# A change to a kernel

A Trainium2 kernel in raw Bass. Each change is traced through the code before it is run; then its result is given, and at the end why.

## The inputs

From the reference program:

~~~python
kernel_name = 'mk_conv_attn_hybrid_d2_conv_nchw96_f8f633'
~~~

The reference program's inputs, by name, type and shape:

~~~text
x: float32 [8, 96, 64, 64]
L0_conv_ln1_g: float32 [96]
L0_conv_ln1_b: float32 [96]
L0_conv_skip_scale: float32 [96]
L0_conv_ln2_g: float32 [96]
L0_conv_ln2_b: float32 [96]
L0_conv_skip_scale2: float32 [96]
L0_conv_in_proj_w: float32 [384, 96]
L0_conv_conv2d_w: float32 [192, 1, 3, 3]
L0_conv_conv2d_b: float32 [192]
L0_conv_x_proj_w: float32 [4, 38, 192]
L0_conv_dt_projs_w: float32 [4, 192, 6]
L0_conv_dt_projs_b: float32 [4, 192]
L0_conv_A_logs: float32 [768, 16]
L0_conv_Ds: float32 [768]
L0_conv_out_norm_g: float32 [192]
L0_conv_out_norm_b: float32 [192]
L0_conv_out_proj_w: float32 [96, 192]
L0_conv_cab_w1: float32 [32, 96, 3, 3]
L0_conv_cab_b1: float32 [32]
L0_conv_cab_w2: float32 [96, 32, 3, 3]
L0_conv_cab_b2: float32 [96]
L0_conv_ca_w1: float32 [3, 96, 1, 1]
L0_conv_ca_b1: float32 [3]
L0_conv_ca_w2: float32 [96, 3, 1, 1]
L0_conv_ca_b2: float32 [96]
L1_attn_Wqkv: float32 [96, 288]
L1_attn_bqkv: float32 [288]
L1_attn_Wff: float32 [96, 96]
L1_attn_bff: float32 [96]
L1_ffn_W1: float32 [384, 96]
L1_ffn_b1: float32 [384]
L1_ffn_W2: float32 [96, 384]
L1_ffn_b2: float32 [96]
~~~

## The kernel

This version passes the check below. Parts that the changes do not touch are left out, as marked.

~~~python
import concourse.bass as bass
import numpy as np
from concourse import mybir
from contextlib import ExitStack
from itertools import accumulate
F32 = mybir.dt.float32
BF16 = mybir.dt.bfloat16
F16 = mybir.dt.float16
F8 = mybir.dt.float8e5
ALU = mybir.AluOpType
ACT = mybir.ActivationFunctionType
AX_X = mybir.AxisListType.X
NB, C, H, W = 8, 96, 64, 64
L = H * W
DI = 2 * C
DA = 128
DR = DI - DA
NS = 16
RANK = 6
XR3 = 3 * (RANK + 2 * NS)
NDIR = 4
DT0, C_ROW, XROWS = 2 * NS, 4 * NS, 6 * NS
PIECE = DT0 + 2 * RANK
LATE = 16
GROUPS = 32
# ... lines 26 to 31 left out
CH = 512
NCH = L // CH
RPC = CH // W
# ... lines 35 to 41 left out
SLOTS = 2
# ... lines 43 to 49 left out
BY_DVE, BY_POOL, TURNED = "dbt"
# ... lines 51 to 55 left out
TRING = 2
# ... lines 57 to 89 left out
def build(nc, x, weights, phase_weights, setup_weights, out, gate_dram, gn_dram):
# ... lines 91 to 94 left out
    x3_col, post_col = pcols["w_x3"][0], pcols["cab1"][0]
# ... lines 96 to 125 left out
    def big(name, slot, parts=128):
# ... lines 127 to 135 left out
    def phase_col(t, name, p=128):
        first, shape = pcols[name]
        first -= post_col if first >= post_col else x3_col if first >= x3_col else 0
# ... lines 139 to 148 left out
    x_tok = at("x_tok", [128, GROUPS, C], F32, B2 + 1536)
    tok_stats = at("tok_stats", [128, GROUPS, 6], F32, C0 + 512)
    tok = {n: at("tok_" + n, [128, GROUPS], F32, C0 + 512 + 768 + 128 * i)
# ... lines 152 to 160 left out
    w_xp = at("w_xp", [128, 5, 128], F32, C0 + 512 + 25088)
    conv_diag = at("conv_diag", [128, PE_TAPS, 128], F32, C0 + 512 + 20480)
    rest = at("rest", [PIECE, SLOTS, CH], F32, C0 + 512)
    ua = big("ua", 0)
    ur = big("ur", KB16)
    parts = at("parts", [XR3, NDIR, L], BF16, 2 * KB16)
    HALF = KB16 // 2
    conv_acc = at("conv_acc", [128, SC], F32, 5 * KB16)
    conv_tap = at("conv_tap", [128, 2, CH], F32, 5 * KB16 + SC * 4)
    ur_rows = at("ur_rows", [128, L // 2], F32, 2 * KB16 + HALF)
    ur_cols = at("ur_cols", [DR, W, HH], F32, 3 * KB16 + HALF)
    xf_nat = big("xf_nat", B0, XROWS)
    xf_col = [at(f"xf_col{i}", [XROWS, L // 2], F32, o) for i, o in enumerate((C0 + 512 + 12288, 5 * KB16 + HALF))]
    hi, mid, low = ([at(f"{n}{i}", [PIECE, L], BF16, o) for i, o in enumerate(where)]
                    for n, where in (("hi", (B1, 4 * KB16)), ("mid", (B1 + HALF, 4 * KB16 + HALF)),
                                     ("low", (C0 + 512 + 4096, 5 * KB16))))
# ... lines 177 to 200 left out
    cpad = at("cpad", [C, H + 2, W], F32, B0)
    hs = at("hs", [C, H + 2, W], F32, B1)
# ... lines 203 to 206 left out
    post_w = at("post_w", [128, n_pcols - post_col], F32, C0 + 512 + 20480)
# ... lines 208 to 212 left out
    kv = at("kv", [128, GROUPS, 2 * C], F32, B0)
# ... lines 214 to 217 left out
    KB1 = CH * 2
    h16 = at("h16", [128, 2, MT, CH], F16, B0)
    h16b = at("h16b", [128, 2, MT, CH], F16, B0 + 6 * KB1)
    h8 = at("h8", [128, 2, MT, CH], F8, B0 + 12 * KB1)
    y16 = at("y16", [C, 2, CH], F16, B0 + 15 * KB1)
    y16b = at("y16b", [C, 2, CH], F16, B0 + 17 * KB1)
    q1 = at("q1", [C, 2, CH], F8, B0 + 19 * KB1)
    setup = at("setup", [128, n_scols], F32, 0)
    dt_r = at("dt_r", [XR3, 8, 128], F32, KB16)
    w_x3_sb = at("w_x3_sb", [128, post_col - x3_col], F32, 2 * KB16)
    w_x3_up = at("w_x3_up", [128, post_col - x3_col], F32, 3 * KB16)
    with ExitStack() as ctx:
        ps2 = [ctx.enter_context(nc.psum_tensor(f"ps{i}", [128, SC], F32)) for i in range(4)]
        ps = [[t[:, s * CH:(s + 1) * CH] for s in range(SLOTS)] for t in ps2]
        setup_names = """w_loaded setup_act setup_dve setup_pool""".split()
        prep_names = """w_in_loaded x_turned gn_scaled gn_ready ln1_unit unit_turned ln1_ready pads_zero xi_mm xi_out mix_mm xr_out za_mm za_out zr_out halo_mm
        gn_stored gates_ready gate_r_stored gate_a_stored conv_mm conv_taps u_ready conv_r conv_p conv_sum ur_ready
        ur_in ur_cols_in xp_mm xp_hi xp_out xp_rest xp_mid xp_low parts_zero bc_stored parts_in pre_mm delta_made delta_ready du_ready b_mm decayed dbu_ready
# ... lines 236 to 246 left out
        S = {n: ctx.enter_context(nc.semaphore(n)) for n in names}
# ... lines 248 to 250 left out
        def load_tok(sp, b, tok_in):
            for g in range(GROUPS):
                sp.dma_start(x_tok[:, g, :], xt[b * GROUPS + g]).then_inc(tok_in, 16)
# ... lines 254 to 263 left out
        def token_moments(dve):
            dve.wait_ge(S["tok_parts"], NCH)
            even, odd = tok_stats[:, :, 1], tok_stats[:, :, 4]
            dve.tensor_tensor(tok["apart"][:, :], even, odd, ALU.subtract).then_inc(S["tok_dve"], 1)
# ... lines 268 to 277 left out
        def group_mean(pe):
            pe.wait_ge(S["tok_dve"], 5)
            pe.matmul(gn_bank[:, 0:GROUPS], col("ones_di"), tok["mean"][:, :], start=True, stop=True)\
              .then_inc(S["tok_mean_mm"], 1)
        def group_second(dve):
            dve.wait_ge(S["tok_mean_mm"], 1)
            dve.tensor_scalar(tok["gmean"][:, :], gn_bank[:, 0:GROUPS], DI / 128, None, ALU.mult).then_inc(S["tok_dve"], 1)
            dve.wait_ge(S["tok_dve"], 7)
            dve.tensor_tensor(tok["off"][:, :], tok["mean"][:, :], tok["gmean"][:, :], ALU.subtract).then_inc(S["tok_dve"], 1)
# ... lines 287 to 290 left out
        def group_var(pe):
            pe.wait_ge(S["tok_dve"], 10)
            pe.matmul(gn_bank[:, GROUPS:2 * GROUPS], col("ones_di"), tok["second"][:, :], start=True, stop=True)\
              .then_inc(S["tok_var_mm"], 1)
        def group_root(act):
            act.wait_ge(S["tok_var_mm"], 1)
            act.activation(tok["scale"][:, :], gn_bank[:, GROUPS:2 * GROUPS], ACT.Ln, bias=col("eps"), scale=DI / 128)\
# ... lines 298 to 318 left out
               .then_inc(S["tok_dve"], 1)
        with nc.Block() as block:
            @block.sync
            def _(sp):
                sp.dma_start(wt[:, :], weights).then_inc(S["w_loaded"], 16)
# ... lines 324 to 344 stand in the diff
                group_second(dve)
                group_shift(dve)
                token_affine(dve)
                nc.vector.tensor_copy(conv_w[:, :], scol(setup, "conv_w"))
                low, up = col("ident")[:, 0:DR], col("ident")[:, DR:128]
                nc.vector.tensor_tensor(fold_w[:, 0:DR], low, up, ALU.add)
                nc.vector.tensor_tensor(fold_w[:, DR:128], low, up, ALU.add)
                for half in range(2):
                    nc.vector.tensor_copy(sel[:, :, half * 128:half * 128 + 128],
                                          scol(setup, "sel", XR3)[:, half, :].unsqueeze(2).broadcast_to([XR3, NS, 128]))
                src = scol(setup, "dt_w", XR3)
                nc.vector.tensor_copy(dt_w[:, 0, :, :], src).then_inc(S["setup_dve"], 1)
                dve.wait_ge(S["setup_dve"], 1)
                nc.vector.tensor_tensor(dt_r[:, :, :], src, dt_w[:, 0, :, :], ALU.subtract).then_inc(S["setup_dve"], 1)
# ... lines 359 to 361 left out
                nc.vector.tensor_tensor(dt_w[:, 2, :, :], dt_r[:, :, :], dt_w[:, 1, :, :], ALU.subtract)
# ... lines 363 to 372 left out
                nc.vector.tensor_copy(b2_q[:, :], b2_q8[:, :])
                dve.wait_ge(S["setup_act"], 1)
                nc.vector.tensor_scalar(a_neg[:, :, :], a_neg[:, :, :], -1.0, None, ALU.mult)
                dve.wait_ge(S["setup_pool"], 1)
                w3, w3_up = phase_col(w_x3_sb, "w_x3"), phase_col(w_x3_up, "w_x3")
# ... lines 378 to 384 stand in the diff
                                last = nc.vector.tensor_copy(w_xp[lo_p:hi_p, i, to:to + count],
                                                             from_[lo_p:hi_p, st, src, first:first + count])
# ... lines 387 to 393 stand in the diff
            def _(pool):
                pool.memset(w_xp[:, :, :], 0.0).then_inc(S["setup_pool"], 1)
        with nc.Block() as block:
            @block.sync
            def _(sp):
# ... lines 399 to 402 left out
        def sl(j):
            return slice(j * CH, (j + 1) * CH)
        def rows(j, by=0):
            return slice(j * RPC + by, j * RPC + by + RPC)
        def rc(ap):
            return ap.rearrange("p (r w) -> p r w", w=W)
# ... lines 409 to 416 left out
        def ln_sum(pe, j, src, ready, bank, freed, done):
            pe.wait_ge(ready, j + 1)
            wait_free(pe, freed, j)
            pe.matmul(bank[0:C, :], col("ones_c", C), src[0:C, sl(j)], start=True, stop=True).then_inc(done, 1)
        def ln_center(dve, j, src, bank, mean_mm, cen, centered):
            dve.wait_ge(mean_mm, j + 1)
            dve.tensor_tensor(cen[:, sl(j)], src[0:C, sl(j)], bank[0:C, :], ALU.subtract).then_inc(centered, 1)
# ... lines 424 to 426 left out
        def ln_root(act, j, bank, var_mm, root, logged, done, p=C):
# ... lines 428 to 434 left out
        def prep_a(img):
            bank = dict(zip(("turn0", "turn1", "unit0", "unit1", "za", "halo", "xi", "mix"), sum(ps, [])))
            with nc.Block() as block:
                @block.sync
                def _(sp):
                    for to, from_, count in ((0, 0, 128 + DR), (128 + DR, 384, DR), (128 + 2 * DR, 128, DR),
                                             (128 + 3 * DR, 256, 128)):
                        sp.dma_start(w_in_sb[:, to:to + count], phase_weights[:, from_:from_ + count])\
                          .then_inc(S["w_in_loaded"], 16)
                    sp.dma_start(w_xp[:, :, :].rearrange("p i c -> p (i c)"), xp_dram).then_inc(S["w_in_loaded"], 16)
# ... lines 445 to 454 left out
                def _(act):
# ... lines 456 to 466 left out
                    def z_out(j):
                        act.wait_ge(S["za_mm"], j + 1)
                        act.copy(gate_a[:, sl(j)], bank["za"]).then_inc(S["za_out"], 1)
                        act.wait_ge(S["mix_mm"], j + 1)
                        p = slice(DR, 128) if j < NCH // 2 else slice(0, DR)
                        act.copy(gate_r[p, sl(j % (NCH // 2))], bank["mix"][p, :]).then_inc(S["zr_out"], 1)
                    staggered((1, unit), (3, affine), (5, z_out))
                @block.vector
                def _(dve):
# ... lines 476 to 489 left out
                    def x_out(j):
# ... lines 491 to 493 left out
                        dve.tensor_copy(pad_a[:, rows(j, 1), 1:W + 1], rc(bank["xi"])).then_inc(S["xi_out"], 1)
                        dve.wait_ge(S["mix_mm"], j + 1)
                        p = slice(0, DR) if j < NCH // 2 else slice(DR, 128)
                        dve.tensor_copy(pad_r[p, rows(j % (NCH // 2), 1), 1:W + 1], rc(bank["mix"][p, :]))\
                           .then_inc(S["xr_out"], 1)
                        if j == NCH // 2:
                            dve.wait_ge(S["halo_mm"], 1)
                            dve.tensor_copy(pad_r[DR:128, 0, 1:W + 1], bank["halo"][DR:128, 0:W])
                            dve.tensor_copy(pad_r[0:DR, HH + 1, 1:W + 1], bank["halo"][0:DR, W:2 * W])
                    staggered((0, normalise), (4, x_out))
                @block.tensor
                def _(pe):
# ... lines 506 to 519 left out
                    def in_proj(j):
# ... lines 521 to 523 left out
                        low, up = w_in[:, 128:256], w_in[:, 128 + DR:256 + DR]
# ... lines 525 to 529 left out
                        pe.matmul(bank["mix"], low if j < NCH // 2 else up, cen1[:, sl(j)], start=True, stop=True)\
                          .then_inc(S["mix_mm"], 1)
                        if j == NCH // 2:
                            pe.matmul(bank["halo"][:, 0:W], up, cen1[:, j * CH - W:j * CH], start=True, stop=True)
                            pe.matmul(bank["halo"][:, W:2 * W], low, cen1[:, j * CH:j * CH + W], start=True, stop=True)\
# ... lines 535 to 539 left out
        def to_parts(eng, o, p, g, piece):
            return eng.dma_start(parts[(3 * o + p) * NS:(3 * o + p + 1) * NS, 2 * g, :],
                                 piece[o][NS * g:NS * g + NS, :])
        def to_parts_dt(eng, o, p, g, piece):
            return eng.dma_start(parts[6 * NS + p * RANK:6 * NS + (p + 1) * RANK, 2 * g + o, :],
                                 piece[o][DT0 + RANK * g:DT0 + RANK * g + RANK, :])
        def to_rows(eng, o, part, g, kind):
            row = NS * g if kind == 0 else C_ROW + NS * g
            if o == 0:
# ... lines 549 to 554 stand in the diff
            def conv_bank(i):
                return conv_ring[i % len(conv_ring)]
            with nc.Block() as block:
                @block.sync
                def _(sp):
# ... lines 560 to 566 left out
                    half_of = ur[DR:128, :].rearrange("p (w h) -> p w h", h=H)
                    sp.dma_start(half_of[:, :, 0:HH], ur_cols[:, :, :]).then_inc(S["ur_cols_in"], 16)
                    sp.dma_start(ur[0:DR, 0:L // 2], ur_rows[0:DR, :]).then_inc(S["ur_in"], 16)
                    sp.dma_start(ur[0:DR, L // 2:L], ur_rows[DR:128, :]).then_inc(S["ur_in"], 16)
                    sp.wait_ge(S["gates_ready"], NCH)
                    sp.dma_start(gate_dram[0:DA, L // 2:L], gate_a[:, L // 2:L]).then_inc(S["gate_a_stored"], 16)
                    sp.wait_ge(S["xp_hi"], NCH)
                    for g in range(2):
                        to_parts(sp, 0, 0, g, hi).then_inc(S["parts_in"], 16)
                        to_parts_dt(sp, 0, 0, g, hi).then_inc(S["parts_in"], 16)
                    sp.wait_ge(S["xp_out"], NCH)
                    for g in range(2):
                        for kind in range(2):
                            to_rows(sp, 0, 0, g, kind).then_inc(S["bc_stored"], 16)
                    sp.wait_ge(S["xp_mid"], NCH)
                    for g in range(2):
                        to_parts(sp, 0, 1, g, mid).then_inc(S["parts_in"], 16)
                        to_parts_dt(sp, 0, 1, g, mid).then_inc(S["parts_in"], 16)
                    sp.wait_ge(S["xp_low"], NCH)
# ... lines 586 to 597 stand in the diff
                    def tap_times(t):
                        tap = pad_r[:, t // 3:t // 3 + POOL_ROWS, t % 3:t % 3 + W]
                        pool.tensor_scalar(rc(conv_tap[:, t % 2, :] if t else conv_acc[:, 0:CH]), tap,
                                           col("conv_wr")[:, t:t + 1], None, ALU.mult).then_inc(S["conv_p"], 1)
                    tap_times(0)
                    tap_times(1)
                    for t in range(1, 9):
                        if t > 1:
                            pool.wait_ge(S["conv_sum"], t - 1)
                        if t < 8:
                            tap_times(t + 1)
# ... lines 609 to 619 stand in the diff
                        wait_free(pe, S["u_ready"], i, len(conv_ring))
                        for s in range(SLOTS):
                            j = i * SLOTS + s
                            for t in range(PE_TAPS):
                                mm = pe.matmul(conv_bank(i)[:, s * CH:(s + 1) * CH], conv_diag[:, t, :],
                                               pad_a[:, rows(j, t // 3), t % 3:t % 3 + W],
                                               start=(t == 0), stop=(t == PE_TAPS - 1))
                        mm.then_inc(S["conv_mm"], 1)
                    def project_a(i):
                        o, j = divmod(i, NCH)
                        if i >= 2 * SLOTS:
                            pe.wait_ge(S["xp_rest"], i - 2 * SLOTS + 1)
                            pe.wait_ge(S["xp_out"], i - 2 * SLOTS + 1)
                        out_ = xp_bank[i % (2 * SLOTS)]
                        if o == 0:
# ... lines 635 to 652 stand in the diff
                    pe.wait_ge(S["ur_ready"], 2)
                    for i in range(2 * SLOTS):
                        project_r(i)
                    for i in range(2 * SLOTS, 2 * NCH):
                        project_a(i)
                        project_r(i)
                @block.scalar
                def _(act):
                    def u_out(i):
                        act.wait_ge(S["conv_taps"], (9 - PE_TAPS) * (i + 1))
                        act.activation(ua[:, i * SC:(i + 1) * SC], conv_bank(i)[:, :], ACT.Silu,
# ... lines 664 to 669 left out
                    def ur_out(src, first, count):
                        bias = col("conv_b", 128, 1)
                        act.activation(ur_rows[:, first * W:(first + count) * W], src, ACT.Silu, bias=bias)
                        turned = ur_cols[:, :, :].rearrange("p w h -> p h w")[:, first:first + count, :]
                        act.activation(turned, rc(src[0:DR, :]), ACT.Silu, bias=bias[0:DR, :])
                        here = ur[DR:128, :].rearrange("p (w h) -> p h w", h=H)[:, HH + first:HH + first + count, :]
                        return act.activation(here, rc(src[DR:128, :]), ACT.Silu, bias=bias[DR:128, :])
# ... lines 677 to 689 left out
                    gates(NCH - 1)
                    u_out(3)
                    def take(i):
                        o, j = divmod(i, NCH)
# ... lines 694 to 711 stand in the diff
                        if before:
                            acc, first, last = rc(conv_acc[:, CH:SC]), POOL_ROWS, POOL_ROWS + OWN_ROWS
                        else:
                            acc, first, last = rc(ps2[2][:, :]), POOL_ROWS + OWN_ROWS, HH
                        tap = pad_r[:, first + t // 3:last + t // 3, t % 3:t % 3 + W]
                        weight = col("conv_wr")[:, t:t + 1]
                        if t == 0:
                            dve.tensor_scalar(acc, tap, weight, None, ALU.mult).then_inc(S["conv_r"], 1)
                        else:
                            dve.wait_ge(S["conv_r"], before + t)
                            dve.scalar_tensor_tensor(acc, tap, weight, acc, ALU.mult, ALU.add)\
                               .then_inc(S["conv_r"], 1)
                    def a_taps(i):
                        acc = rc(conv_bank(i)[:, :])
                        for k, t in enumerate(range(PE_TAPS, 9)):
                            first = i * SLOTS * RPC + t // 3
                            tap = pad_a[:, first:first + SLOTS * RPC, t % 3:t % 3 + W]
# ... lines 729 to 743 left out
                    a_taps(3)
                    def remainder(i):
                        o, j = divmod(i, NCH)
                        dve.wait_ge(S["xp_hi"], i + 1)
# ... lines 748 to 760 stand in the diff
                        if i > 0:
                            lowest(i - 1)
        def scan():
            pb, pc, py = ps2[0:2], ps2[2], ps2[3]
            def chunk_at(T, c):
                return c if T < 3 else NSC - 1 - c
            def span(first, n):
                return slice(first, first + n)
            def chunk(t, T, at):
                if T % 3 == 1:
                    return t[:, :].rearrange("p (h w) -> p w h", w=W)[:, span(at * (SC // H), SC // H), :]
                return t[:, span(at * SC, SC)]
            def like(t, T):
                return t.rearrange("p (w h) -> p w h", h=H) if T % 3 == 1 else t
            def part_cols(at, k, q, own=slice(0, XR3)):
                return parts[own, k, span(at * SC + q * CH, CH)]
# ... lines 777 to 803 left out
            with nc.Block() as block:
                @block.sync
                def _(sp):
# ... lines 807 to 815 left out
                    def steps(T, c, previous, following):
                        g = c + T * NSC
                        at = chunk_at(T, c)
                        if T == 0 and following[0] == 1:
                            sp.wait_ge(S["bc_stored"], 12 * 16)
# ... lines 821 to 830 left out
                    def late(i):
                        if i < 4:
                            to_rows(sp, 1, 1, i // 2, i % 2).then_inc(S["bc_stored"], 16)
                        else:
                            p = (i - 4) // 4
                            which = to_parts if i % 2 == 0 else to_parts_dt
                            which(sp, 1, p, i // 2 % 2, (hi, mid, low)[p]).then_inc(S["parts_in"], 16)
                    def spread_b(T, at, g, n):
# ... lines 839 to 844 stand in the diff
                @block.tensor
                def _(pe):
                    pe.sem_inc(S["summed"], CREDIT)
                    def spread(T, at, bank, n):
                        first = (0, 128, 64)[T % 3]
                        own = slice(0, 3 * NS) if T == 0 else slice(0, XR3)
                        for q in range(2):
                            mm = pe.matmul(bank[:, q * CH:(q + 1) * CH], sel[own, n, first:first + 128],
                                           part_cols(at, 2 * (T // 3), q, own), start=True, stop=True)
                        return mm
                    def pre_dt(T, at):
                        ways = [(2 * (T // 3) + T % 3,) * 2] if T % 3 < 2 else \
                            [(2 * (T // 3) + h, 4 + 2 * (T // 3) + h) for h in range(2)]
                        own = slice(6 * NS, XR3) if T == 0 else slice(0, XR3)
                        for q in range(2):
                            for i, (k, w) in enumerate(ways):
                                for p in range(3):
                                    mm = pe.matmul(pc[:, q * CH:(q + 1) * CH], dt_w[own, p, w, :],
# ... lines 863 to 865 left out
                    def turn_b(T, at, g):
                        pe.wait_ge(S["delta_ready"], g + 1)
                        own = slice(0, 3 * NS) if T == 0 else slice(0, XR3)
                        first, count = orders(T)[0] * 128, len(orders(T))
                        for j in range(BLOCKS):
                            block_cols = parts[own, 2 * (T // 3), span(at * SC + j * 128, 128)]
                            to = 16 * j
                            for few in TURNS[T % 3]:
                                states = sel[own, few, first:first + 128 * count:128]
                                columns = len(range(NS)[few]) * count
                                out_ = pc[:, to:to + columns].rearrange("p (i o) -> p i o", o=count)
                                mm = pe.matmul(out_, block_cols, states, start=True, stop=True)
# ... lines 878 to 885 left out
                    def turn_back(g, n):
                        pe.wait_ge(S["dbut_made"], so_far(TURNED, g, n))
                        src = dbu_t[so_far(TURNED, g, n) % TRING]
                        for j in range(BLOCKS):
                            mm = pe.transpose(pb[n % 2][:, j * 128:(j + 1) * 128], src[:, j, :], col("ident"))
                        mm.then_inc(S["turned"], 1)
                    def add_up(g, n):
# ... lines 893 to 898 left out
                        for q in range(2):
                            mm = pe.matmul(py[:, q * CH:(q + 1) * CH], col("ident"),
                                           state[:, slot(g, n), q * CH:(q + 1) * CH],
                                           start=(n == 0), stop=(n == NS - 1))
                        mm.then_inc(S["summed"], 1)
                    def add_y(T, at):
                        old = (ua, None, ur, ya, None, yr)[T]
                        for q in range(2):
                            o = py[:, q * CH:(q + 1) * CH]
                            if T % 3 == 1:
                                by_col = ya[:, :].rearrange("p (h w) -> p w h", w=W)[:, rows(2 * at + q), :]
                                pe.matmul(rc(o), col("ident"), by_col, start=False, stop=False)
# ... lines 911 to 913 left out
                    def steps(T, c, previous, following):
                        g = c + T * NSC
                        at = chunk_at(T, c)
                        for n in range(NS):
# ... lines 918 to 931 left out
                                turn_b(0, 0, 0)
                            if g == 0 and n == 1:
                                turn_du(0)
                            if n == PRE_AT and following:
                                next_at = chunk_at(*following)
# ... lines 937 to 942 stand in the diff
                            if n == DUT_AT and following:
                                turn_du(g + 1)
                    pre_dt(0, 0)
                    each_chunk(steps)
                    for n in range(SUMS_AT[0][0], NS):
                        add_up(6 * NSC - 1, n)
                @block.scalar
                def _(act):
                    for q in ("carried", "y_taken"):
                        act.sem_inc(S[q], CREDIT)
                    def take_y(T, at, g):
                        if g == 0:
                            act.wait_ge(S["parts_in"], 24 * 16)
                            act.wait_ge(S["bc_stored"], 12 * 16)
                        act.wait_ge(S["summed"], (g + 1) * NS + CREDIT)
                        if T == 5:
                            act.copy(y5[0:DR, span(at * SC, SC)], py[0:DR, :])
                            by_row = y5[DR:128, :].rearrange("p (h w) -> p h w", w=W)
                            last = act.copy(by_row[:, :, span(at * (SC // H), SC // H)],
                                            py[DR:128, :].rearrange("p (w h) -> p h w", h=H))
                        else:
                            last = act.copy(chunk(yr if T == 2 else ya, T, at), like(py[:, :], T))
                        last.then_inc(S["y_taken"], 1)
                    def carry_on(T, g, n):
                        last = SC - 1 if T < 3 else 0
                        act.wait_ge(S["scanned"], g * NS + n + 1 + CREDIT)
                        act.copy(carry[:, n:n + 1], state[:, slot(g, n), last:last + 1]).then_inc(S["carried"], 1)
# ... lines 970 to 975 left out
                    def delta_out(g):
                        act.wait_ge(S["du_ready"], g + 1)
                        act.wait_ge(S["decayed"], max(g - 1, 0) * NS)
                        act.copy(delta[:, g % 2, :], pc[:, :]).then_inc(S["delta_ready"], 1)
                    def b_out(T, g):
                        count = turned_columns(T)
                        act.wait_ge(S["bt_mm"], g + 1)
                        act.copy(b_t[:, g % 2, :, 0:count],
                                 pc[:, 0:16 * BLOCKS].rearrange("p (j i) -> p j i", i=16)[:, :, 0:count])\
                           .then_inc(S["bt_out"], 1)
                    def du_out(g):
# ... lines 987 to 989 left out
                        act.copy(du_t[:, :, :], pc[:, :].rearrange("p (j d) -> p j d", d=128))\
                           .then_inc(S["dut_out"], 1)
                    def times_b(T, g, n, half):
                        turn = so_far(TURNED, g, n)
                        if half == 0:
# ... lines 995 to 1000 left out
                        for j in range(half * BLOCKS // 2, (half + 1) * BLOCKS // 2):
                            for o in range(count):
                                i = turned_states(T).index(n) * count + o
                                part = slice(o * wide, (o + 1) * wide)
                                last = act.activation(dbu_t[turn % TRING][:, j, part], du_t[:, j, part], ACT.Copy,
                                                      scale=b_t[:, g % 2, j, i:i + 1])
                        if half == 1:
                            last.then_inc(S["dbut_made"], 1)
                    def turned_products(T, g, at_step, ahead):
                        for n, halves in TURN_AT[T % 3].items():
                            for half, when in enumerate(halves):
                                if when == at_step and (when > n) == ahead and made(g, n) == TURNED:
                                    times_b(T, g, n, half)
# ... lines 1014 to 1048 left out
                def _(dve):
                    dve.sem_inc(S["scanned"], CREDIT)
                    def u_of(T, at):
                        return chunk(ur if T % 3 == 2 else ua, T, at)
# ... lines 1053 to 1060 left out
                    def steps(T, c, previous, following):
                        g = c + T * NSC
                        after = (following[0], chunk_at(*following)) if following else None
                        way = slice(None, None, 1 if T < 3 else -1)
# ... lines 1065 to 1094 left out
                        dve.wait_ge(S["carried"], (6 * NSC - 1) * NS + n + 1 + CREDIT)
                        dve.wait_ge(S[f"c_in_{n % CRING}"], c_landed(5, NSC - 1, n))
                        here = state[:, slot(6 * NSC - 1, n), :]
                        dve.tensor_tensor(here, here, c_sb[:, n % CRING, :], ALU.mult).then_inc(S["tail_weighted"], 1)
                @block.gpsimd
# ... lines 1100 to 1105 stand in the diff
                        pool.wait_ge(S["b_in_0"], b_landed(g, n))
                        if before:
                            h, m = [x for x in order_of if made(*x) == BY_POOL][before - 1]
                            pool.wait_ge(S["scanned"], h * NS + m + 1 + CREDIT)
# ... lines 1110 to 1123 left out
        def post(img, b):
# ... lines 1125 to 1130 left out
            with nc.Block() as block:
                @block.sync
                def _(sp):
                    for part, here in ((slice(0, FIRST * CH), "back_first"), (slice(FIRST * CH, L), "back_in")):
# ... lines 1135 to 1137 left out
                    sp.dma_start(post_w[:, :], phase_weights[:, post_col:n_pcols]).then_inc(S["back_in"], 16)
# ... lines 1139 to 1144 left out
                    for i in range(STORES):
                        sp.wait_ge(S["y_ready"], NCH // STORES * (i + 1))
                        part = slice(i * L // STORES, (i + 1) * L // STORES)
                        sp.dma_start(img(ov)[:, part], x3[:, part])\
                          .then_inc(S["stored" if i < STORES - 1 else "last_stored"], 16)
                    if b + 1 < NB:
                        sp.wait_ge(S["x_tok_in"], 16 * GROUPS)
                @block.tensor
                def _(pe):
# ... lines 1154 to 1172 left out
                    def cab1(j):
# ... lines 1174 to 1180 left out
                        for t in range(3):
                            mm = pe.matmul(bank[f"cab1_{j % 2}"][0:C, :], phase_col(post_w, "cab1", C)[:, t, :],
                                           cpad[:, rows(j, t), :], start=(t == 0), stop=(t == 2))
# ... lines 1184 to 1191 left out
                    def cab2(j):
# ... lines 1193 to 1197 left out
                        for t in range(3):
                            mm = pe.matmul(bank[f"cab2_{j % 2}"][0:C, :], phase_col(post_w, "cab2", C)[:, t, :],
                                           hs[:, rows(j, t), :], start=(t == 0), stop=(t == 2))
# ... lines 1201 to 1229 left out
                    def kv_sum(j):
                        pe.wait_ge(S["kv_copied"], 2 * j + 2)
                        for t in range(4 * j, 4 * j + 4):
                            mm = pe.matmul(bank["kvt"][0:C, 0:C], kv[:, t, C:2 * C], kv[:, t, 0:C],
                                           start=(t == 0), stop=(t == GROUPS - 1))
# ... lines 1235 to 1287 left out
                def _(act):
                    ln_exp_tables(act)
                    def yr_copy(j):
                        act.wait_ge(S["yr_mm"], j + 1)
                        act.copy(yrc[:, sl(j)], bank[f"yr{j % 2}"][0:DR, :]).then_inc(S["yr_copied"], 1)
# ... lines 1293 to 1296 left out
                    def ln2_affine(j):
                        act.wait_ge(S["ln2_unit"], j + 1)
                        act.activation(cpad[:, rows(j, 1), :], rc(cen2[:, sl(j)]), ACT.Identity,
                                       bias=col("ln2", C, 1), scale=col("ln2", C, 0)).then_inc(S["ln2_ready"], 1)
                    def gelu(j):
# ... lines 1302 to 1304 left out
                        for i in range(3):
                            dst, src = (slice(1, W), slice(0, W - 1)) if i == 0 else \
# ... lines 1307 to 1349 left out
                    act.copy(m_sb[:, :], bank["m"][0:C, 0:C]).then_inc(S["m_out"], 1)
                    def half(j):
                        if j >= 2:
                            act.wait_ge(S["h_biased"], j - 1)
                        for m in range(MT):
                            act.wait_ge(S["h_mm"], j * MT + m + 1)
                            act.copy(h16[:, j % 2, m, :], bank[f"h{m}"]).then_inc(S["h_half"], 1)
                    def y_half(j):
# ... lines 1358 to 1360 left out
                        act.copy(y16[:, j % 2, :], bank["y"][0:C, :]).then_inc(S["y_half"], 1)
# ... lines 1362 to 1368 left out
                def _(pool):
                    for j in range(NCH):
# ... lines 1371 to 1373 left out
                        if j == 4:
                            pool.wait_ge(S["gated"], 1)
                            pool.memset(cpad[:, 0:1, :], 0.0).then_inc(S["cpad_zero"], 1)
                            pool.memset(cpad[:, H + 1:H + 2, :], 0.0).then_inc(S["cpad_zero"], 1)
# ... lines 1378 to 1388 left out
                def _(dve):
# ... lines 1390 to 1397 left out
                        dve.scalar_tensor_tensor(ya[:, sl(j)], ya[:, sl(j)], col("on")[:, 0, 0:1], rs[:, sl(j)],
                                                 ALU.mult, ALU.mult).then_inc(S["on_unit"], 1)
                        dve.scalar_tensor_tensor(yrc[:, sl(j)], yrc[:, sl(j)], col("on", DR)[:, 1, 0:1],
                                                 rs[0:DR, sl(j)], ALU.mult, ALU.mult).then_inc(S["on_unit"], 1)
# ... lines 1402 to 1407 left out
                        dve.scalar_tensor_tensor(ya[:, sl(j)], ya[:, sl(j)], col("on")[:, 0, 1:2], gate_a2[:, sl(j)],
                                                 ALU.add, ALU.mult)
                        dve.wait_ge(S["on_unit"], 2 * j + 2)
                        dve.scalar_tensor_tensor(yrc[:, sl(j)], yrc[:, sl(j)], col("on", DR)[:, 1, 1:2],
                                                 gate_r2[:, sl(j)], ALU.add, ALU.mult).then_inc(S["gated"], 1)
# ... lines 1413 to 1421 left out
                    def sides(j):
# ... lines 1423 to 1426 left out
                        for i in range(3):
                            dst, src = (slice(1, W), slice(0, W - 1)) if i == 0 else \
# ... lines 1429 to 1432 left out
                    def hidden_sum(j):
# ... lines 1434 to 1438 left out
                        if j == NCH - 1:
                            dve.tensor_reduce(small[0:C, 29:30], hs[:, H, :], AX_X, ALU.add).then_inc(S["pooled"], 1)
# ... lines 1441 to 1444 left out
                            for to, row in ((17, 29), (18, 28)):
                                dve.tensor_tensor(small[0:C, to:to + 1], small[0:C, 16:17], small[0:C, row:row + 1],
                                                  ALU.subtract).then_inc(S["pooled"], 1)
                    def next_part(j):
                        if b + 1 < NB:
                            if j == 0:
                                dve.wait_ge(S["x_tok_in"], 16 * GROUPS)
# ... lines 1452 to 1523 left out
def pack(inputs):
# ... lines 1525 to 1553 left out
    for k in range(NDIR):
        half = slice(DR * (k % 2), DR * (k % 2) + DR)
# ... lines 1556 to 1575 left out
    on = _np.zeros((128, 2, 2), _np.float32)
# ... lines 1577 to 1634 left out
~~~

## The check

Each version is built for the chip and then run in the instruction-level simulator with its race detector on. The run must end, and the outputs must be finite and agree with the reference within bounds. A version can fail by a data race, a semaphore race, a deadlock, NaN or inf, wrong values, a read of memory that it has not written, or a refusal by the build. The simulator fills memory that was never written with NaN and refuses most reads of bytes that still belong to an earlier tile.

## Change 1, to the kernel above

~~~diff
--- before.py
+++ after.py
@@ -324,21 +324,22 @@
                 sp.dma_start(setup[:, :], setup_weights).then_inc(S["w_loaded"], 16)
                 sp.dma_start(w_x3_sb[:, :], phase_weights[:, x3_col:post_col]).then_inc(S["w_loaded"], 16)
                 sp.dma_start(w_x3_up[DR:128, :], phase_weights[0:DR, x3_col:post_col]).then_inc(S["w_loaded"], 16)
+                sp.dma_start(w_x3_up[0:DR, :], phase_weights[DR:128, x3_col:post_col]).then_inc(S["w_loaded"], 16)
                 load_tok(sp, 0, S["w_loaded"])
-                sp.wait_ge(S["w_loaded"], 64 + 16 * GROUPS)
+                sp.wait_ge(S["w_loaded"], 80 + 16 * GROUPS)
                 sp.wait_ge(S["setup_dve"], 7)
                 sp.dma_start(xp_dram, w_xp[:, :, :].rearrange("p i c -> p (i c)")).then_inc(S["w_loaded"], 16)
-                sp.wait_ge(S["w_loaded"], 80 + 16 * GROUPS)
+                sp.wait_ge(S["w_loaded"], 96 + 16 * GROUPS)
             @block.scalar
             def _(act):
-                act.wait_ge(S["w_loaded"], 64 + 16 * GROUPS)
+                act.wait_ge(S["w_loaded"], 80 + 16 * GROUPS)
                 ln_exp_tables(act)
                 group_root(act)
                 token_root(act)
                 nc.scalar.activation(a_neg[:, :, :], scol(setup, "a_log"), ACT.Exp).then_inc(S["setup_act"], 1)
             @block.vector
             def _(dve):
-                dve.wait_ge(S["w_loaded"], 64 + 16 * GROUPS)
+                dve.wait_ge(S["w_loaded"], 80 + 16 * GROUPS)
                 for j in range(NCH):
                     token_part(dve, j)
                 token_moments(dve)
@@ -378,7 +379,8 @@
                 for g in range(2):
                     for order in range(2):
                         places = ((w3, order, order, 0, 128), (w3, 2 + order, 2, DR * order, DR * order + DR))
-                        for from_, i, src, lo_p, hi_p in places + (((w3_up, 4, 2, DR, 128),) if order == 0 else ()):
+                        other_half = (w3_up, 4, 2, DR, 128) if order == 0 else (w3_up, 3, 2, 0, DR)
+                        for from_, i, src, lo_p, hi_p in places + (other_half,):
                             for to, st, first, count in ((NS * g, 2 * g, 3 * NS * order, NS),
                                                          (C_ROW + NS * g, 2 * g + 1, 3 * NS * order, NS),
                                                          (DT0 + RANK * g, 2 * g + order, 6 * NS, RANK)):
@@ -387,7 +389,7 @@
                 last.then_inc(S["setup_dve"], 1)
             @block.tensor
             def _(pe):
-                pe.wait_ge(S["w_loaded"], 64 + 16 * GROUPS)
+                pe.wait_ge(S["w_loaded"], 80 + 16 * GROUPS)
                 group_mean(pe)
                 group_var(pe)
             @block.gpsimd
@@ -549,6 +551,14 @@
                 return eng.dma_start(bc_dram[2 * g + kind, 0], xf_nat[row:row + NS, :])
             return eng.dma_start(bc_dram[2 * g + kind, 1, :, part * (L // 2):(part + 1) * (L // 2)],
                                  xf_col[part][row:row + NS, :])
+        def turned_rows(t, j):
+            return t.rearrange("p (w h) -> p w h", h=H)[:, :, RPC * j:RPC * j + RPC]
+        def wh(t):
+            return t.rearrange("p (w h) -> p w h", h=RPC)
+        def piece_of(t, o, j):
+            return t[o][:, sl(j)] if o == 0 else turned_rows(t[o][:, :], j)
+        def in_order(t, o):
+            return t if o == 0 else wh(t)
         def prep_b():
             xp_bank = [ps[2 + i // SLOTS][i % SLOTS] for i in range(2 * SLOTS)]
             conv_ring = (ps2[0], ps2[1], ps2[3])
@@ -586,12 +596,14 @@
                     for g in range(2):
                         to_parts(sp, 0, 2, g, low).then_inc(S["parts_in"], 16)
                         to_parts_dt(sp, 0, 2, g, low).then_inc(S["parts_in"], 16)
-                    sp.wait_ge(S["xp_out"], NCH + NCH // 2)
+                    sp.wait_ge(S["xp_out"], 2 * NCH)
                     for g in range(2):
                         for kind in range(2):
                             to_rows(sp, 1, 0, g, kind).then_inc(S["bc_stored"], 16)
                     sp.wait_ge(S["gate_a_stored"], 32)
-                    sp.wait_ge(S["bc_stored"], 8 * 16)
+                    sp.wait_ge(S["ur_cols_in"], 16)
+                    sp.wait_ge(S["ur_in"], 32)
+                    sp.wait_ge(S["bc_stored"], 4 * 16)
                     sp.wait_ge(S["parts_in"], 12 * 16)
                 @block.gpsimd
                 def _(pool):
@@ -609,11 +621,12 @@
                         pool.wait_ge(S["conv_p"], t + 1)
                         pool.tensor_tensor(conv_acc[:, 0:CH], conv_acc[:, 0:CH], conv_tap[:, t % 2, :], ALU.add)\
                             .then_inc(S["conv_sum"], 1)
-                    pool.wait_ge(S["ur_cols_in"], 16)
-                    pool.wait_ge(S["ur_in"], 32)
-                    pool.wait_ge(S["xp_mm"], NCH)
-                    for k in (1, 3):
-                        pool.memset(parts[0:6 * NS, k, :], 0.0).then_inc(S["parts_zero"], 1)
+                    def middle(i):
+                        o, j = divmod(i, NCH)
+                        pool.wait_ge(S["xp_rest"], i + 1)
+                        pool.tensor_copy(piece_of(mid, o, j), in_order(rest[:, i % SLOTS, :], o)).then_inc(S["xp_mid"], 1)
+                    for i in range(2 * NCH):
+                        middle(i)
                 @block.tensor
                 def _(pe):
                     for i in range(NCH // SLOTS):
@@ -635,18 +648,19 @@
                             pe.wait_ge(S["u_ready"], max(j // SLOTS + 1, 3 if i >= SLOTS else 0))
                             pe.matmul(out_, w_xp[:, 0, :], ua[:, sl(j)], start=True, stop=False)
                         else:
-                            by_col = ua[:, :].rearrange("p (h w) -> p w h", w=W)[:, rows(j), :]
-                            pe.matmul(rc(out_), w_xp[:, 1, :], by_col, start=True, stop=False)
+                            pe.matmul(out_.rearrange("p (w h) -> p h w", h=RPC), w_xp[:, 1, :], rc(ua[:, sl(j)]),
+                                      start=True, stop=False)
                     def project_r(i):
                         o, j = divmod(i, NCH)
-                        if i == NCH:
-                            pe.wait_ge(S["ur_cols_in"], 16)
+                        out_ = xp_bank[i % (2 * SLOTS)]
                         if o == 0:
-                            weight, src = w_xp[:, 2 if j < NCH // 2 else 4, :], ur_rows[:, sl(j % (NCH // 2))]
+                            pe.matmul(out_, w_xp[:, 2 if j < NCH // 2 else 4, :], ur_rows[:, sl(j % (NCH // 2))],
+                                      start=False, stop=True).then_inc(S["xp_mm"], 1)
                         else:
-                            weight, src = w_xp[DR:128, 3, :], ur[DR:128, sl(j)]
-                        pe.matmul(xp_bank[i % (2 * SLOTS)], weight, src, start=False, stop=True)\
-                          .then_inc(S["xp_mm"], 1)
+                            half = slice(0, DR) if j < NCH // 2 else slice(DR, 128)
+                            pe.matmul(out_.rearrange("p (w h) -> p h w", h=RPC), w_xp[half, 3, :],
+                                      rc(ur_rows[half, sl(j % (NCH // 2))]),
+                                      start=False, stop=True).then_inc(S["xp_mm"], 1)
                     pe.wait_ge(S["ur_ready"], 1)
                     for i in range(2 * SLOTS):
                         project_a(i)
@@ -694,18 +708,16 @@
                         if i == NCH:
                             act.wait_ge(S["gate_r_stored"], 32)
                         act.wait_ge(S["xp_mm"], i + 1)
-                        act.copy(hi[o][:, sl(j)], xp_bank[i % (2 * SLOTS)][0:PIECE, :]).then_inc(S["xp_hi"], 1)
-                        xf = xf_nat[:, sl(j)] if o == 0 else xf_col[j // 4][:, sl(j % 4)]
-                        act.copy(xf, xp_bank[i % (2 * SLOTS)][0:XROWS, :]).then_inc(S["xp_out"], 1)
-                    def middle(i):
-                        o, j = divmod(i, NCH)
-                        act.wait_ge(S["xp_rest"], i + 1)
-                        act.copy(mid[o][:, sl(j)], rest[:, i % SLOTS, :]).then_inc(S["xp_mid"], 1)
-                    for i in range(2 * NCH + 1):
-                        if i < 2 * NCH:
-                            take(i)
-                        if i > 0:
-                            middle(i - 1)
+                        bank = xp_bank[i % (2 * SLOTS)]
+                        act.copy(piece_of(hi, o, j), in_order(bank[0:PIECE, :], o)).then_inc(S["xp_hi"], 1)
+                        if o == 0:
+                            act.copy(xf_nat[:, sl(j)], bank[0:XROWS, :]).then_inc(S["xp_out"], 1)
+                        else:
+                            act.copy(turned_rows(xf_col[0][:, :], j), wh(bank[0:XROWS, 0:CH // 2]))
+                            act.copy(turned_rows(xf_col[1][:, :], j), wh(bank[0:XROWS, CH // 2:CH]))\
+                               .then_inc(S["xp_out"], 1)
+                    for i in range(2 * NCH):
+                        take(i)
                 @block.vector
                 def _(dve):
                     def r_tap(t, before=0):
@@ -748,13 +760,13 @@
                         dve.wait_ge(S["xp_out"], i + 1)
                         if i >= SLOTS:
                             dve.wait_ge(S["xp_low"], i - SLOTS + 1)
-                        dve.tensor_tensor(rest[:, i % SLOTS, :], xp_bank[i % (2 * SLOTS)][0:PIECE, :],
-                                          hi[o][:, sl(j)], ALU.subtract).then_inc(S["xp_rest"], 1)
+                        dve.tensor_tensor(in_order(rest[:, i % SLOTS, :], o), in_order(xp_bank[i % (2 * SLOTS)][0:PIECE, :], o),
+                                          piece_of(hi, o, j), ALU.subtract).then_inc(S["xp_rest"], 1)
                     def lowest(i):
                         o, j = divmod(i, NCH)
                         dve.wait_ge(S["xp_mid"], i + 1)
-                        dve.tensor_tensor(low[o][:, sl(j)], rest[:, i % SLOTS, :], mid[o][:, sl(j)], ALU.subtract)\
-                           .then_inc(S["xp_low"], 1)
+                        dve.tensor_tensor(piece_of(low, o, j), in_order(rest[:, i % SLOTS, :], o), piece_of(mid, o, j),
+                                          ALU.subtract).then_inc(S["xp_low"], 1)
                     for i in range(2 * NCH + 1):
                         if i < 2 * NCH:
                             remainder(i)
@@ -839,6 +851,7 @@
                         if made(g, n) == BY_POOL:
                             sp.wait_ge(S["dbu_pooled"], so_far(BY_POOL, g, n) - 1 + CREDIT)
                             spread_row(T, at, 0, n, b_sb[:, :], "b_in_0")
+                    sp.wait_ge(S["bc_stored"], 8 * 16)
                     for n in range(B_AHEAD):
                         spread_b(0, 0, 0, n)
                     each_chunk(steps)
@@ -937,6 +950,7 @@
                                 pe.wait_ge(S["dut_out"], g + 1)
                                 if g == NSC - 1:
                                     pe.wait_ge(S["parts_in"], 24 * 16)
+                                    pe.wait_ge(S["parts_zero"], 2)
                                 pre_dt(following[0], next_at)
                             if n == BT_AT and following:
                                 turn_b(following[0], chunk_at(*following), g + 1)
@@ -1100,6 +1114,8 @@
                 def _(pool):
                     pool.sem_inc(S["weighted"], CREDIT)
                     pool.sem_inc(S["dbu_pooled"], CREDIT)
+                    for k in (1, 3):
+                        pool.memset(parts[0:6 * NS, k, :], 0.0).then_inc(S["parts_zero"], 1)
                     def times_b(g, n):
                         before = so_far(BY_POOL, g, n) - 1
                         pool.wait_ge(S["du_ready"], g + 1)
~~~

### Trace

1. Hunks in order.
 - Setup: a DMA fills `w_x3_up[0:DR, :]`; `w_loaded` waits rise by 16.
 - Setup DVE: `other_half` adds a copy into `w_xp[0:64, 3, :]` for order 1.
 - Setup PE: the same new `w_loaded` count.
 - Helpers: `turned_rows`, `wh`, `piece_of`, `in_order`.
 - prep_b SP: `xp_out` wait becomes `2 * NCH`; `ur_cols_in`, `ur_in` waits added; `bc_stored` wait falls from 8*16 to 4*16.
 - prep_b Pool: the `parts` memsets and three waits leave; `middle` arrives, writing `mid`.
 - prep_b PE: order 1 reads `ua` and `ur_rows` naturally and writes `xp_bank` with a turned output pattern.
 - ACT: `take` writes turned `hi[1]` and both `xf_col`; `middle` leaves.
 - DVE: `remainder`, `lowest` use the new views.
 - scan: SP waits `bc_stored` 8*16; PE waits `parts_zero` 2; Pool does the memsets.

2. Setup counts. Before: four loads ahead of `load_tok` give 64 + 16*32. Now five give 80 + 512 = 592, and the xp_dram store makes 608 = 96 + 512. SP issues that store only after passing 592, so each wait asks for everything outstanding. All four engines' waits changed together.

3. Does `w_xp[0:64, 3, :]` hold the right weights? Order 1 copies from `w_x3_up` partitions 0..63, loaded from `phase_weights[DR:128, ...]`. The partner `(w3, 3, 2, 64, 128)` uses the same rows at partitions 64..127, with the same `src` 2 and the same `first` = 48 (or 96 for dt). Both halves therefore hold the same matrix. `w_x3_up` is now written on all 128 partitions before the read at `w_loaded` 592. The last copy still carries the `setup_dve` increment, and the store's wait of 7 stands.

4. Shapes for order 1. RPC = 8, CH = 512. `out_.rearrange("p (w h) -> p h w", h=8)` is [128, 8, 64], and `rc(ua[:, sl(j)])` is [128, 8, 64]. Element (w, h) sits at w*8+h of the bank. `project_r` uses the same output. At j=0 `half` is 0:64 with ur_rows columns 0..511; at j=4 it is 64:128 with columns 0..511, which is image rows 32 to 39, matching `ur[0:DR, L // 2:L]` from `ur_rows[DR:128, :]`; at j=7 it ends at row 63. Both operands start on partition 0 or 64. The group starts with `start=True` over all 512 columns and all output partitions, then accumulates once. The output stays in one bank; the strided pattern costs time only.

5. Destination views. `turned_rows(hi[1], j)` is [76 partitions, if PIECE = 32+12 is 44, 64, 8]. Correction: PIECE = 44, so it is [44, 64, 8], equal to `wh` of a 512-column bank. For `xf_col[0]`, 2048 columns give w = 32, and `bank[:, 0:256]` gives [96, 32, 8]; columns 256..511 are w = 32..63 and go to `xf_col[1]`. Part 0 is the first L/2 in column order, which `to_rows` expects. Each part is complete only after j = 7, and the SP wait `2 * NCH` covers that.

6. Is `middle` on Pool legal and ordered? `rest` and `mid` are both SBUF, so no PSUM operand reaches GpSimd. Pool waits `xp_rest` i+1. For i=8, mid1 at 4*KB16+HALF may lie over a gate buffer; ACT waits `gate_r_stored` 32 before `xp_hi` 9, DVE waits that before `xp_rest` 9, so Pool inherits the order. For i=2, `remainder(2)` needs `xp_low` 1, which followed `xp_mid` 1, so slot 0 of `rest` is free. At i=15, DVE does remainder(15), lowest(14), then lowest(15) on `xp_mid` 16. No cycle.

7. PSUM banks. `project_a(4)` waits `xp_rest` 1 and `xp_out` 1. DVE reads the bank after `xp_out`, so ACT and DVE do not collide. For order 1 two ACT copies precede the single `xp_out`; the increment is on the later, and ScalarE is FIFO. The last reader, DVE, gives `xp_rest`. These accesses are ordered.

8. Does order 1 touch anything live? `low1` lies over `conv_acc` and `conv_tap`. Their last readers run before `ur_ready` 2, and all `project_r` calls follow that wait. `xf_col1` starts at 5*KB16+HALF, just past the 8192 bytes of those two buffers.

9. Moved memset. `parts[:, 1, :]` is at 2*KB16+HALF, exactly `ur_rows`; `parts[:, 3, :]` is `ur_cols`. PE now reads `ur_rows` until i=15, so the memset had to leave prep_b. SP waits `ur_cols_in` 16 and `ur_in` 32 before the block ends, so those DMAs have read. In scan the late dt DMAs write partitions 96 and up, the memset 0..95. The first reader of k=1 is `pre_dt` for T=1, issued at g = NSC-1 behind `parts_zero` 2. T=0 reads only k=0. Closed for these buffers.

10. `bc_stored`. SP issues four `to_rows(sp, 0, ...)` after `xp_out` 8, then four `to_rows(sp, 1, 0, ...)` after `xp_out` 16. No wait on `bc_stored` lies between. Then comes `sp.wait_ge(S["bc_stored"], 4 * 16)`. Up to 128 can arrive from eight DMAs. Which 64 satisfy the wait? The Trainium skill's DMA page says completion is not FIFO per issuing engine, and that two DMAs in flight sharing a semaphore let a threshold pass before the earlier has landed. For example early engine completions of the turned stores can fill the count to 64 while another engine still reads `xf_nat` for a natural-order store.

11. Does another wait repair this? `gate_a_stored`, `ur_in` and `parts_in` are other semaphores and say nothing of the turned stores. The later `bc_stored` 8*16 in scan is a full count and protects `bc_dram` readers, but only SP makes that wait, and for the turned stores the block boundary before it has only the ambiguous 64. Elsewhere partial counts are avoided: `back_first` beside `back_in`, `last_stored` beside `stored`.

12. What of `xf_col[0]`, still being read when scan starts? PE, ACT and DVE begin without waiting for 128. The scan buffers' addresses (lines 177 to 200) are left out, so an overlap cannot be established; nor can one with `xf_nat` at B0.

13. Weighing. The arithmetic, views, operands and other waits hold. The fault found is the 64-threshold on a semaphore with eight unordered increments of 16 in flight, met in the first image at the end of prep_b. A data race on `xf_col[0]` or `xf_nat` in scan is possible and would be later. The forecast is a semaphore race; the version passes only if the check treats DMAs of one queue as completing in order.

Verdict before the run: it fails with a semaphore race (chance of passing: 36 in 100).

### Result

The version failed with a semaphore race.

~~~text
SemaphoreRace: SP (I-855) waits for semaphore $140 bc_stored >= 64, which can be met by SP (I-832) (incremented it to 16), SP (I-833) (incremented it to 32), SP (I-834) (incremented it to 48), SP (I-835) (incremented it to 64) and also by SP (I-847) (incremented it to 80), SP (I-848) (incremented it to 96), SP (I-849) (incremented it to 112), SP (I-850) (incremented it to 128): on hardware the wait may pass after either.
~~~

## Trying a fix

Step 10 found it: the `bc_stored` wait for 64 can be met by I-832 to I-835 or by I-847 to I-850, the eight `to_rows` stores. A wait for 128 at the block end counts all eight and also keeps `xf_col[0]` untouched until its stores finish reading.

~~~diff
--- before.py
+++ after.py
@@ -604,5 +604,5 @@
                     sp.wait_ge(S["ur_cols_in"], 16)
                     sp.wait_ge(S["ur_in"], 32)
-                    sp.wait_ge(S["bc_stored"], 4 * 16)
+                    sp.wait_ge(S["bc_stored"], 8 * 16)
                     sp.wait_ge(S["parts_in"], 12 * 16)
                 @block.gpsimd
~~~

With 128 required, every one of the eight issued increments is counted, and the four late stores are issued only after the wait. No store can stand in for another, and none is still reading its source when scan begins. The equal wait in scan becomes redundant but harmless. No cycle arises, since the stores need only earlier work. The remaining risk is a second fault in the turned writes or the moved memsets, perhaps over a buffer in left-out lines. Chance of passing: 83 in 100.

The patched version passed the check.

The run confirms that the count of 128 removes the ambiguity and that no second fault stops the simulated run; the patched version was not run on a chip. The patch cures the fault. It gives up the overlap of the turned stores with the start of `scan`. A wait for 64 placed before the turned stores would also mend the count. Whether that overlap was safe rests on left-out addresses.

## Why change 1 failed

A threshold on a shared DMA semaphore shows which transfers landed only when no increment outside the counted ones can arrive before they have all arrived. An uncounted increment is safe when it is ordered after the wait or after the increments that the wait counted; the turned stores' increments are ordered after neither. The rule comes from the message and from the Trainium skill's DMA page. Before the change `sp.wait_ge(S["bc_stored"], 8 * 16)` closed prep_b with the full count.

On a chip the wait can really pass early. Whether scan can overwrite `xf_col[0]` while a turned store still reads it depends on buffer addresses that are left out, so damage to data is unclear.

The trace in hindsight. The forecast was right, and by the reported cause. Step 10 decided it. The recounts hold: 592 and 608 for `w_loaded`, 44 for `PIECE`, 8192 bytes for `conv_acc` with `conv_tap`. Step 8 leans on left-out lines for "Their last readers run before `ur_ready` 2", and step 12 for "begin without waiting for 128". Step 9 goes too far with "so the memset had to leave prep_b": placed after the `middle` loop and behind the waits for `ur_cols_in` and `ur_in`, it could have stayed, since `xp_rest` 16 follows `xp_mm` 16. The result settles which wait is ambiguous. The doubt of step 12 about `xf_nat` and `xf_col[0]` goes in the patched version, which waits for all eight stores before prep_b ends. Whether the failing version could have damaged `xf_col[0]` stays open.

To carry over. When a change lowers a wait on a DMA semaphore from the full count, add up every increment that is not ordered after that wait, leaving out those ordered after the increments that it is meant to count. If the sum exceeds the threshold, reaching the threshold does not show that the earlier DMAs are the ones that finished.
